# A change to a kernel

A Trainium2 kernel in raw Bass. Each change is traced through the code before it is run; then its result is given, and at the end why.

## The inputs

From the reference program:

~~~python
kernel_name = 'mk_conv_seq_d4_conv_nchw512_r4_b485a4'
~~~

The reference program's inputs, by name, type and shape:

~~~text
x: float32 [2, 128, 16, 16]
L0_conv_gamma: float32 [128]
L0_conv_beta: float32 [128]
L0_conv_wq: float32 [128, 128]
L0_conv_bq: float32 [128]
L0_conv_wk: float32 [128, 128]
L0_conv_bk: float32 [128]
L0_conv_wv: float32 [128, 128]
L0_conv_bv: float32 [128]
L0_conv_wp: float32 [128, 128]
L0_conv_bp: float32 [128]
L1_conv_Wq: float32 [16, 128]
L1_conv_bq: float32 [16]
L1_conv_Wk: float32 [16, 128]
L1_conv_bk: float32 [16]
L1_conv_Wv: float32 [128, 128]
L1_conv_bv: float32 [128]
L1_conv_gamma_pam: float32 [1]
L1_conv_gamma_cam: float32 [1]
L2_conv_Wq: float32 [192, 128]
L2_conv_Wk: float32 [192, 128]
L2_conv_Wv: float32 [128, 128]
L2_conv_Wout: float32 [128, 128]
L2_conv_bout: float32 [128]
L3_conv_norm_g: float32 [128, 1, 1]
L3_conv_q_w: float32 [128, 128]
L3_conv_q_dw: float32 [128, 1, 3, 3]
L3_conv_k_w: float32 [128, 128]
L3_conv_k_dw: float32 [128, 1, 3, 3]
L3_conv_v_w: float32 [128, 128]
L3_conv_v_dw: float32 [128, 1, 3, 3]
L3_conv_out_w: float32 [128, 128]
L3_conv_out_norm_g: float32 [128, 1, 1]
L3_conv_ff_g1: float32 [128, 1, 1]
L3_conv_ff_w1: float32 [256, 128]
L3_conv_ff_g2: float32 [256, 1, 1]
L3_conv_ff_w2: float32 [128, 256]
~~~

## The kernel

This version passes the check below. Parts that the changes do not touch are left out, as marked.

~~~python
import concourse.bass as bass
from concourse import mybir
from contextlib import ExitStack
NB = 2
C = 128
H = W = 16
N = H * W
NT = N // 128
CQ = C // 8
HEADS, D = 8, 16
QUAD = 32
HG = C // QUAD
NG = HEADS // HG
EMB = 64
HID = 2 * C
TAPS = 9
# ... lines 17 to 36 left out
def build(nc, x, pack_a, pack_b, pack_c, taps, out):
# ... lines 38 to 41 left out
    with ExitStack() as ctx:
        def sb(name, shape):
            return ctx.enter_context(nc.sbuf_tensor(name, shape, fp32))
# ... lines 45 to 52 left out
        def A(name):
            return wa[:, at_a[name][0]:at_a[name][1]]
        def B(name):
            return wb[:, at_b[name][0]:at_b[name][1]]
        def K(name):
            return wc[:, at_c[name][0]:at_c[name][1]]
        ident = A("ident")
        tapw = sb("tapw", [128, TAPS * C])
        convw = sb("convw", [128, TAPS, C])
        wg = sb("wg", [128, 3 * C])
        wpvT = sb("wpvT", [128, C])
        bias0 = sb("bias0", [128, 1])
# ... lines 65 to 70 stand in the diff
        w2g = sb("w2g", [128, 2, C])
        warm = sb16("warm", [128, 512])
        gelu_first = sb("gelu_first", [128, 1])
        mhalf = sb("mhalf", [128, 4])
        def per_batch(name, shape):
            return [sb(f"{name}_{b}", shape) for b in range(NB)]
        x0 = per_batch("x0", [128, N])
        st0 = per_batch("st0", [128, 6])
        mv0 = sb("mv0", [128, NB, 2])
        gs0 = sb("gs0", [128, NB, 2])
        nm0, ve0, rstd0, a0, nb0 = (sb(name, [128, NB]) for name in ("nm0", "ve0", "rstd0", "a0", "nb0"))
# ... lines 82 to 114 left out
        x3, xc3 = per_batch("x3", [128, N]), per_batch("xc3", [128, N])
# ... lines 116 to 118 left out
        rs3 = per_batch("rs3", [128, 4, NT])
        fsh = [per_batch(f"fsh{dx}", [128, H + 2, W]) for dx in range(3)]
        vacc = per_batch("vacc", [128, H, W])
        vprod = [p2[n // NT][:, n % NT, :].rearrange("p (h w) -> p h w", h=H) for n in range(TAPS - 1)]
# ... lines 123 to 125 left out
        ek, ekT = per_batch("ek", [128, N]), per_batch("ekT", [128, NT, C])
        v3 = per_batch("v3", [128, NT, C])
        mq, sq, rq = (per_batch(n, [128, NT, HEADS]) for n in ("mq", "sq", "rq"))
# ... lines 129 to 137 stand in the diff
        LA, LB, LC, LD = (bank[6], bank[4]), (bank[3], bank[7]), (bank[2], bank[0]), (bank[5], bank[1])
        STEPS = NB * HEADS
        def head_of(u):
# ... lines 141 to 143 left out
        CENTRE_FIRST = [(0, 0), (0, -1)] + [(dy, dx) for dy in (-1, 0, 1) for dx in (-1, 0, 1) if (dy, dx) not in ((0, 0), (0, -1))]
        def tap(name, dy, dx):
            return K(name)[:, 3 * (dy + 1) + dx + 1:3 * (dy + 1) + dx + 2]
# ... lines 147 to 149 left out
        NAMES = """a2_in warm_set vec a_in x0_in x1_in b_in c_in tap_in zeroed mhalf_set wg_done conv_w wpv_p wpv_w bias0_w gbv_w outw_c w1g_w w1c_w
            w2g_w w1m_p w2m_p w2c_w gin0_d g0_p ve0_d rstd0_d hn0_d q0_p k0_p v0_p q0_d k0_d v0_d s0_p max0_d e0_d
            rs0_d t0_p pT0_d rb0_p rb0_d pv0_p x1_d qk1_p v1_p q1_d k1_d v1_d s1_p max1_d e1_d rs1_d t1_p
# ... lines 153 to 160 stand in the diff
        @block.sync
        def _(sp):
            sp.dma_start(x0[0][:, :], x[0].rearrange("c h w -> c (h w)")).then_inc(s["x0_in"], 16)
# ... lines 164 to 169 left out
            for part in range(PARTS):
                for n, places in enumerate((slice(PARTS * part, min(PARTS * (part + 1), PAIRS)), slice(part, PAIRS, PARTS))):
                    if part < PARTS - 1:
                        sp.wait_ge(s["part_d"], 2 * part + n + 1)
                    else:
                        sp.wait_ge(s["parts_d"], n + 1)
                    rows = stacks_dram[n].rearrange("h d j n -> (h d) j n")[:, places, :]
                    copies = len(range(PAIRS)[places])
                    sp.dma_start(rows, parts2[n][:, part:part + 1, :].broadcast_to([128, copies, N])).then_inc(s["spilled"], 16)
            sp.wait_ge(s["spilled"], 16 * 2 * PARTS)
# ... lines 180 to 182 left out
            for b in range(NB):
                sp.wait_ge(s["y_d"], b + 1)
                sp.dma_start(out[b].rearrange("c h w -> c (h w)"), y[b][:, :]).then_inc(s["stored"], 16)
            sp.wait_ge(s["stored"], 16 * NB)
        @block.gpsimd
        def _(pool):
# ... lines 189 to 192 left out
            for b in range(NB):
                nc.gpsimd.memset(v2[b][:, :, :], 0.0).then_inc(s["v2_zeroed"], 1)
# ... lines 195 to 202 left out
            nc.gpsimd.tensor_scalar(w1g[:, :], K("w1T"), A("ff_g1"), 1.0, ALU.mult, ALU.mult).then_inc(s["w1g_w"], 1)
# ... lines 204 to 222 left out
            def v_sums(first, last):
                def stage(b):
                    for n in range(first, last):
                        (oy, ox), (iy, ix) = shifted(*CENTRE_FIRST[n])
                        pool.wait_ge(s["vprod_d"], TAPS * b + n + 1)
                        if n > 1:
                            pool.wait_ge(s["vsum_d"], (TAPS - 1) * b + n - 1)
                        nc.gpsimd.tensor_add(vacc[b][:, oy, ox], vacc[b][:, oy, ox], vprod[n - 1][:, iy, ix]).then_inc(s["vsum_d"], 1)
                return stage
            def rs2_widen(b):
                pool.wait_ge(s["rs2_d"], b + 1)
                nc.gpsimd.tensor_copy(rsx2[b][:, :, :, :], rsum2[b][:, :, :].unsqueeze(3).broadcast_to([128, NT, HEADS, D])).then_inc(s["rsx2_d"], 1)
# ... lines 235 to 238 left out
        def _(act):
# ... lines 240 to 245 left out
            def k0_evac(b):
                act.wait_ge(s["k0_p"], b + 1)
                nc.scalar.activation(k0[b][:, :], bank[4 * b + 1][:, 0:N], ACT.Identity, bias=A("bk0")).then_inc(s["k0_d"], 1)
            def v0_evac(b):
                act.wait_ge(s["v0_p"], b + 1)
                nc.scalar.activation(v0[b][:, :, :], tiles(bank[4 * b + 2], 4)[:, 0:NT, :], ACT.Copy).then_inc(s["v0_d"], 1)
            def exps0(b):
                exps(b, bank[4 * b + 3], p0, nmax[b][:, 0:NT], psums[b][:, 0:NT], s["max0_d"], s["e0_d"])
            def p0T_evac(b):
                act.wait_ge(s["t0_p"], b + 1)
                nc.scalar.activation(pT0[b][:, :, :], tiles(bank[4 * b]), ACT.Copy).then_inc(s["pT0b_d"], 1)
            def rb0_evac(b):
                act.wait_ge(s["rb0_p"], b + 1)
                nc.scalar.activation(rb0[b][:, :], bank[4 * b + 1][:, 0:N], ACT.Copy).then_inc(s["rb0_d"], 1)
            def k1_evac(b):
                act.wait_ge(s["qk1_p"], b + 1)
                nc.scalar.activation(k1[b][:, :], bank[4 * b][QUAD:2 * QUAD, 0:N], ACT.Identity, bias=A("bk1")[0:QUAD, :]).then_inc(s["k1_d"], 1)
            def v1_evac(b):
                act.wait_ge(s["v1_p"], b + 1)
                nc.scalar.activation(v1[b][:, :, :], tiles(bank[4 * b + 3], 4)[:, 0:NT, :], ACT.Copy, scale=A("gpam")).then_inc(s["v1_d"], 1)
            def exps1(b):
                exps(b, bank[4 * b + 2], p1, nmax[b][:, NT:2 * NT], psums[b][:, NT:2 * NT], s["max1_d"], s["e1_d"])
            def p1T_evac(b):
                act.wait_ge(s["t1_p"], b + 1)
                nc.scalar.activation(pT1[b][:, :, :], tiles(bank[4 * b]), ACT.Copy).then_inc(s["pT1b_d"], 1)
            def rb1_evac(b):
                act.wait_ge(s["rb1_p"], b + 1)
                nc.scalar.activation(rb1[b][:, :], bank[4 * b + 1][:, 0:N], ACT.Copy).then_inc(s["rb1_d"], 1)
# ... lines 274 to 286 stand in the diff
                act.wait_ge(s["v2_zeroed"], b + 1)
                heads = tiles(bank[4 * b + 2], 4)[:, 0:NT, :].rearrange("p t (i e d) -> p t i e d", i=HG, e=NG)
                padded = v2[b][:, :, :].rearrange("p t (g i e d) -> p t g i e d", g=NG, i=HG, e=NG)
                for g in range(NG):
                    nc.scalar.activation(padded[:, :, g, :, g, :], heads[:, :, :, g, :], ACT.Copy).then_inc(s["v2_d"], 1)
# ... lines 292 to 299 left out
            def head_evac(u):
# ... lines 301 to 303 left out
                nc.scalar.activation(pT2[u % PT2_RING][:, :, :], tiles(bank[4 + u % T2_BANKS]), ACT.Copy).then_inc(s["pT2o_d"], 1)
            def rb2_evac(b):
                act.wait_ge(s["rb2_p"], b + 1)
                nc.scalar.activation(rb2[b][:, :], LA[b][:, 0:N], ACT.Copy).then_inc(s["rb2_d"], 1)
            def rs2_widen(b):
                act.wait_ge(s["rs2_d"], b + 1)
                nc.scalar.activation(rsx2[b][:, :, :, :], rsum2[b][:, :, :].unsqueeze(3).broadcast_to([128, NT, HEADS, D]),
                                     ACT.Copy).then_inc(s["rsx2_d"], 1)
            def shift_edges(b):
                act.wait_ge(s["f_d"], b + 1)
                act.wait_ge(s["zeroed"], 3 * NB)
                nc.scalar.activation(fsh[0][b][:, 1:H + 1, 1:W], fsh[1][b][:, 1:H + 1, 0:W - 1], ACT.Copy).then_inc(s["f0_d"], 1)
                nc.scalar.activation(fsh[2][b][:, 1:H + 1, 0:W - 1], fsh[1][b][:, 1:H + 1, 1:W], ACT.Copy).then_inc(s["f2_d"], 1)
            def v_products(first, last):
                def stage(b):
                    act.wait_ge(s["v1x1_p"], b + 1)
                    act.wait_ge(s["t2_p"], STEPS)
                    for n in range(first, last):
                        if b and n:
                            act.wait_ge(s["vsum_d"], n)
                        dst = vprod[n - 1] if n else vacc[b][:, :, :]
                        nc.scalar.activation(dst, LC[b][:, 0:N].rearrange("p (h w) -> p h w", h=H), ACT.Copy,
                                             scale=tap("vdw", *CENTRE_FIRST[n])).then_inc(s["vprod_d"], 1)
                return stage
# ... lines 328 to 330 left out
            def k_exp(b):
# ... lines 332 to 334 left out
            def ekT_evac(b):
                act.wait_ge(s["ekT_p"], b + 1)
                nc.scalar.activation(ekT[b][:, :, :], tiles(LB[b], 4)[:, 0:NT, :], ACT.Copy).then_inc(s["ekT_d"], 1)
            def v3_evac(b):
                act.wait_ge(s["v3_p"], b + 1)
                nc.scalar.activation(v3[b][:, :, :], tiles(LD[b], 4)[:, 0:NT, :], ACT.Copy).then_inc(s["v3_d"], 1)
            def qT_evac(b):
                act.wait_ge(s["qT_p"], b + 1)
                nc.scalar.activation(qT[b][:, :], LB[b][:, 0:N], ACT.Copy).then_inc(s["qT_d"], 1)
# ... lines 344 to 352 stand in the diff
            def gelu(b):
                act.wait_ge(s["rs5_d"], b + 1)
                act.wait_ge(s["h_p"], b + 1)
                for t in range(NT):
                    nc.scalar.activation(h3[b][:, t, :], tiles(LD[b])[:, t, :], ACT.Gelu,
                                         scale=rs3[b][:, 2, t:t + 1]).then_inc(s["h_d"], 1)
# ... lines 359 to 367 stand in the diff
                for n, src in enumerate((q2[1], k2[1])):
                    nc.scalar.activation(parts2[n][:, 0, :], src[:, :], ACT.Copy).then_inc(s["part_d"], 1)
            def second_parts(b):
# ... lines 371 to 377 stand in the diff
            for u in range(STEPS + LAG):
                if u >= LAG and (u - LAG) % 2:
                    head_evac(u - LAG)
                if u < STEPS:
                    head_exps(u)
                if u == 0:
# ... lines 384 to 395 stand in the diff
            counts = {}
            def vec_done(name):
                counts.setdefault(name, []).append(sum(len(c) for c in counts.values()) + 1)
            def vec_at(name, nth):
                return counts[name][nth - 1]
            def vec_last(name):
                return counts[name][-1]
            def norm_stats(b, n, src, ready, ve_d, count):
                for t in range(NT):
                    dve.wait_ge(ready, count(t))
                    nc.vector.bn_stats(st3[b][:, n, t, :], src(t)).then_inc(s["vec"], 1)
                    vec_done("st")
                dve.wait_ge(s["vec"], vec_last("st"))
                for t in range(NT):
                    nc.vector.bn_aggr(mv3[b][:, n, t, :], st3[b][:, n, t, :]).then_inc(s["vec"], 1)
                    vec_done("mv")
                dve.wait_ge(s["vec"], vec_last("mv"))
                nc.vector.tensor_scalar_add(ve3[b][:, n, :], mv3[b][:, n, :, 1], EPS_LN).then_inc(ve_d, 1)
            def row_max(b, scores, ready, nm, max_d):
                dve.wait_ge(ready, b + 1)
                nc.vector.tensor_reduce(nm, tiles(scores), AX.X, ALU.max, negate=True).then_inc(max_d, 1)
# ... lines 417 to 421 left out
            for b in range(NB):
                dve.wait_ge(s["vec"], vec_at("st0", b + 1))
                nc.vector.bn_aggr(mv0[:, b, :], st0[b][:, :]).then_inc(s["vec"], 1)
                vec_done("mv0")
            for b in range(NB):
                dve.wait_ge(s["vec"], vec_at("mv0", b + 1))
                nc.vector.scalar_tensor_tensor(mv0[:, b, 1:2], mv0[:, b, 0:1], mv0[:, b, 0:1], mv0[:, b, 1:2],
                                               ALU.mult, ALU.add).then_inc(s["gin0_d"], 1)
            dve.wait_ge(s["g0_p"], 1)
            nc.vector.tensor_copy(gs0[:, :, :].rearrange("p b m -> p (b m)"), bank[0][:, 0:2 * NB]).then_inc(s["vec"], 1)
            vec_done("g0")
            dve.wait_ge(s["vec"], vec_at("g0", 1))
            nc.vector.scalar_tensor_tensor(nm0[:, :], gs0[:, :, 0], -1.0, gs0[:, :, 0], ALU.mult, ALU.mult).then_inc(s["vec"], 1)
            vec_done("nm0")
            dve.wait_ge(s["vec"], vec_at("nm0", 1))
            nc.vector.scalar_tensor_tensor(ve0[:, :], gs0[:, :, 1], EPS_GN, nm0[:, :], ALU.add, ALU.add).then_inc(s["ve0_d"], 1)
            dve.wait_ge(s["rstd0_d"], 1)
            nc.vector.tensor_scalar_mul(a0[:, :], rstd0[:, :], A("gamma")).then_inc(s["vec"], 1)
            vec_done("a0")
            dve.wait_ge(s["vec"], vec_at("a0", 1))
            for b in range(NB):
                nc.vector.scalar_tensor_tensor(nb0[:, b:b + 1], a0[:, b:b + 1], gs0[:, b, 0:1], A("beta"),
                                               ALU.mult, ALU.subtract).then_inc(s["vec"], 1)
                vec_done("nb0")
            for b in range(NB):
                dve.wait_ge(s["vec"], vec_at("nb0", b + 1))
                nc.vector.tensor_scalar(hn0[b][:, :], x0[b][:, :], a0[:, b:b + 1], nb0[:, b:b + 1],
                                        ALU.mult, ALU.subtract).then_inc(s["hn0_d"], 1)
            dve.wait_ge(s["wpv_p"], 1)
            nc.vector.tensor_copy(wpvT[:, :], bank[3][:, 0:C]).then_inc(s["wpv_w"], 1)
            nc.vector.tensor_add(bias0[:, :], bank[3][:, C:C + 1], A("bp0")).then_inc(s["bias0_w"], 1)
            def q0_evac(b):
                dve.wait_ge(s["q0_p"], b + 1)
                nc.vector.tensor_scalar(q0[b][:, :], bank[4 * b][:, 0:N], A("bq0"), float(C) ** -0.5,
                                        ALU.add, ALU.mult).then_inc(s["q0_d"], 1)
            def xb0_sum(b):
                dve.wait_ge(s["bias0_w"], 1)
                nc.vector.tensor_scalar_add(xb0[b][:, :], x0[b][:, :], bias0[:, :]).then_inc(s["vec"], 1)
# ... lines 460 to 465 left out
            def p0T_evac(b):
                dve.wait_ge(s["t0_p"], b + 1)
                nc.vector.tensor_copy(pT0[b][:, :, :], tiles(bank[4 * b])).then_inc(s["pT0_d"], 1)
            def centre_ff_1(b):
                dve.wait_ge(s["w1m_p"], 1)
                nc.vector.tensor_sub(w1c[:, :], w1g[:, :], bank[6][:, 0:HID]).then_inc(s["w1c_w"], 1)
            def centre_ff_2(b):
                dve.wait_ge(s["w2m_p"], 1)
# ... lines 474 to 479 stand in the diff
                nc.vector.tensor_mul(t0[b][:, :], bank[4 * b + 2][:, 0:N], rb0[b][:, :]).then_inc(s["vec"], 1)
                vec_done("n0")
                dve.wait_ge(s["vec"], vec_at("n0", b + 1))
                dve.wait_ge(s["vec"], vec_at("xb0", b + 1))
                nc.vector.tensor_add(x1[b][:, :], t0[b][:, :], xb0[b][:, :]).then_inc(s["x1_d"], 1)
            def q1_evac(b):
                dve.wait_ge(s["qk1_p"], b + 1)
                nc.vector.tensor_scalar_add(q1[b][:, :], bank[4 * b][0:QUAD, 0:N], A("bq1")[0:QUAD, :]).then_inc(s["q1_d"], 1)
            def xb1_sum(b):
                if b == 0:
                    nc.vector.tensor_mul(gbv[:, :], A("gpam"), A("bv1")).then_inc(s["gbv_w"], 1)
                    dve.wait_ge(s["gbv_w"], 1)
                dve.wait_ge(s["x1_d"], b + 1)
                nc.vector.tensor_scalar_add(xb1[b][:, :], x1[b][:, :], gbv[:, :]).then_inc(s["vec"], 1)
# ... lines 494 to 499 left out
            def p1T_evac(b):
                dve.wait_ge(s["t1_p"], b + 1)
                nc.vector.tensor_copy(pT1[b][:, :, :], tiles(bank[4 * b])).then_inc(s["pT1_d"], 1)
            def embedding_evac(b):
                dve.wait_ge(s["emb_p"], 1)
                nc.vector.tensor_scalar(qe2[:, :], bank[5][:, 0:N], D ** -0.5, None, ALU.mult).then_inc(s["vec"], 1)
                vec_done("qe2")
                nc.vector.tensor_copy(ke2[:, :], bank[5][:, N:2 * N]).then_inc(s["emb_d"], 1)
            def pam_sum(b):
                dve.wait_ge(s["pv1_p"], b + 1)
                dve.wait_ge(s["rb1_d"], b + 1)
                nc.vector.tensor_mul(t1[b][:, :], bank[4 * b + 3][:, 0:N], rb1[b][:, :]).then_inc(s["vec"], 1)
                vec_done("n1")
                dve.wait_ge(s["vec"], vec_at("n1", b + 1))
                dve.wait_ge(s["vec"], vec_at("xb1", b + 1))
                nc.vector.tensor_add(pam[b][:, :], t1[b][:, :], xb1[b][:, :]).then_inc(s["pam_d"], 1)
            def centre_outw(b):
                dve.wait_ge(s["c_in"], 16)
                nc.vector.tensor_scalar(outwc[:, :], K("outwT"), 0.5, None, ALU.mult).then_inc(s["vec"], 1)
                vec_done("outw_half")
                dve.wait_ge(s["vec"], vec_at("outw_half", 1))
                nc.vector.reduce_sum(outws[:, 0:1], outwc[:, :], AX.X).then_inc(s["vec"], 1)
                vec_done("outw_sum")
                dve.wait_ge(s["vec"], vec_at("outw_sum", 1))
                nc.vector.tensor_scalar(outws[:, 1:2], outws[:, 0:1], -1.0 / C, None, ALU.mult).then_inc(s["vec"], 1)
                vec_done("outw_neg")
                dve.wait_ge(s["vec"], vec_at("outw_neg", 1))
                nc.vector.tensor_scalar_add(outwc[:, :], outwc[:, :], outws[:, 1:2]).then_inc(s["outw_c"], 1)
# ... lines 528 to 593 left out
            def k_taps(b, first=0, last=TAPS):
# ... lines 595 to 615 left out
                dve.wait_ge(s["vec"], vec_at("kc", b + 1))
# ... lines 617 to 627 left out
            def q_max(b):
                dve.wait_ge(s["q3_p"], b + 1)
                q = tiles(LA[b], 4)[:, 0:NT, :].rearrange("p t (h d) -> p t h d", h=HEADS)
                nc.vector.tensor_reduce(mq[b][:, :, :], q, AX.X, ALU.max).then_inc(s["vec"], 1)
                vec_done("mq")
                dve.wait_ge(s["vec"], vec_at("mq", b + 1))
                nc.vector.tensor_tensor(qs[b][:, :, :, :], q, heads(mq, b), ALU.subtract).then_inc(s["qs_d"], 1)
            def q_norm(b):
# ... lines 636 to 638 left out
                dve.wait_ge(s["vec"], vec_at("sq", b + 1))
                nc.vector.reciprocal(rq[b][:, :, :], sq[b][:, :, :]).then_inc(s["vec"], 1)
                vec_done("rq")
                dve.wait_ge(s["vec"], vec_at("rq", b + 1))
                nc.vector.tensor_tensor(qn[b][:, :, :, :], eq[b][:, :, :, :], heads(rq, b), ALU.mult).then_inc(s["qn_d"], 1)
            def k_sums(b):
# ... lines 645 to 647 left out
                dve.wait_ge(s["vec"], vec_at("rkr", b + 1))
                nc.vector.tensor_scalar(rsk[b][:, 1:2], rsk[b][:, 0:1], D ** -0.5, None, ALU.mult).then_inc(s["vec"], 1)
                vec_done("rk")
            def context(b):
                dve.wait_ge(s["ctx_p"], b + 1)
                dve.wait_ge(s["vec"], vec_at("rk", b + 1))
                nc.vector.scalar_tensor_tensor(cm[b][:, :], LC[b][:, 0:C], rsk[b][:, 1:2], K("headmask"),
                                               ALU.mult, ALU.mult).then_inc(s["cm_d"], 1)
            def silu(b):
                dve.wait_ge(s["th_d"], b + 1)
                nc.vector.scalar_tensor_tensor(s3[b][:, :], th[b][:, :], 1.0, LA[b][:, 0:N],
                                               ALU.add, ALU.mult).then_inc(s["s3_d"], 1)
# ... lines 660 to 682 stand in the diff
                    nc.vector.tensor_sub(rest2[n][:, :], src[:, :], parts2[n][:, 0, :]).then_inc(s["rest_d"], 1)
            def third_parts(b):
                for n in range(2):
                    dve.wait_ge(s["part_d"], n + 3)
                    nc.vector.tensor_sub(parts2[n][:, 2, :], rest2[n][:, :], parts2[n][:, 1, :]).then_inc(s["parts_d"], 1)
            between = {8: head_sums, 12: o2_norm, 13: x3_sum, 14: x3_stats, 16: f_norm}
            for u in range(STEPS + LAG):
# ... lines 690 to 699 left out
                if u in between:
                    between[u](0)
            for stage, b in ((head_sums, 1), (k_taps_0, 0), (k_taps_3, 0), (o2_norm, 1), (k_taps_6, 0), (x3_sum, 1), (x3_stats, 1),
                             (k_taps_8, 0), (f_norm, 1), (q_max, 0), (k_sums, 0), (k_taps_0, 1), (q_norm, 0), (k_taps_3, 1),
# ... lines 704 to 710 stand in the diff
            def spread(dst, rows, width=128):
                return nc.tensor.transpose(dst, rows, ident)
            def transposes(dst, src, done, ready=None, count=0):
                for t in range(NT):
                    if ready is not None:
                        pe.wait_ge(ready, count + t + 1)
                    for i in range(NT):
                        last = nc.tensor.transpose(tiles(dst)[:, i, t * 128:(t + 1) * 128],
                                                   src[:, t, i * 128:(i + 1) * 128], ident)
# ... lines 720 to 732 left out
            nc.tensor.matmul(bank[3][:, C:C + 1], A("wpT0"), A("bv0"), start=True, stop=True).then_inc(s["wpv_p"], 1)
            keep_clock(2, bank[7])
            def q0_product(b):
                pe.wait_ge(s["hn0_d"], b + 1)
                nc.tensor.matmul(bank[4 * b][:, 0:N], A("wqT0"), hn0[b][:, :], start=True, stop=True).then_inc(s["q0_p"], 1)
            def k0_product(b):
                nc.tensor.matmul(bank[4 * b + 1][:, 0:N], A("wkT0"), hn0[b][:, :], start=True, stop=True).then_inc(s["k0_p"], 1)
# ... lines 740 to 745 left out
            def scores0(b):
# ... lines 747 to 749 left out
                for t in range(NT):
                    last = nc.tensor.matmul(tiles(bank[4 * b + 3])[:, t, :], q0[b][:, t * 128:(t + 1) * 128], k0[b][:, :],
                                            start=True, stop=True)
                last.then_inc(s["s0_p"], 1)
            def ff_mean_1(b):
                pe.wait_ge(s["c_in"], 16)
                pe.wait_ge(s["w1g_w"], 1)
                pe.wait_ge(s["e1_d"], NT * NB)
                nc.tensor.matmul(bank[6][:, 0:HID], K("cmean"), w1g[:, :], start=True, stop=True).then_inc(s["w1m_p"], 1)
            def ff_mean_2(b):
# ... lines 760 to 767 stand in the diff
                for t in range(NT):
                    last = spread(bank[4 * b + 1][:, t * 128:(t + 1) * 128], rs[b][:, t:t + 1].broadcast_to([128, 128]))
                last.then_inc(rb_p, 1)
# ... lines 771 to 795 left out
            def embedding(b):
                for n, we in enumerate(("wqe", "wke")):
                    last = nc.tensor.matmul(bank[5][:, n * N:(n + 1) * N], B(we)[0:EMB, :], B("emb")[0:EMB, :], start=True, stop=True)
                last.then_inc(s["emb_p"], 1)
            def p1_transposes(b):
                transposes(bank[4 * b], p1[b], s["t1_p"], s["e1_d"], NT * b)
            def scale1(b):
                pe.wait_ge(s["rs1_d"], b + 1)
                if b == 1:
                    pe.wait_ge(s["emb_d"], 1)
# ... lines 806 to 812 left out
            def pam_transposes(b):
                pe.wait_ge(s["pam_d"], b + 1)
                for t in range(NT):
                    last = nc.tensor.transpose(bank[4 * b][:, t * C:(t + 1) * C], pam[b][:, t * 128:(t + 1) * 128], ident)
# ... lines 817 to 821 left out
                                            start=(t == 0), stop=(t == NT - 1))
                last.then_inc(s["cen_p"], 1)
            def ce_transpose(b):
                pe.wait_ge(s["ce_d"], b + 1)
                if b == 1:
                    pe.wait_ge(s["w2c_w"], 2)
                nc.tensor.transpose(bank[4 * b + 2][:, 0:C], ce[b][:, :], ident).then_inc(s["ceT_p"], 1)
            def co_product(b):
                pe.wait_ge(s["ceT_d"], b + 1)
                nc.tensor.matmul(bank[4 * b + 3][:, 0:N], ceT[b][:, :], pam[b][:, :], start=True, stop=True).then_inc(s["co_p"], 1)
            def qk2(b):
                pe.wait_ge(s["x2_d"], b + 1)
# ... lines 834 to 839 stand in the diff
                last.then_inc(s["v2_p"], 1)
            for stage, b in ((q0_product, 0), (k0_product, 0), (q0_product, 1), (k0_product, 1), (scores0, 0), (scores0, 1),
                             (v0_product, 0), (v0_product, 1), (p0_transposes, 0), (scale0, 0), (p0_transposes, 1), (scale0, 1), (mix0, 0),
                             (mix0, 1),
                             (qk1_product, 0), (v1_product, 0), (qk1_product, 1), (scores1, 0), (scores1, 1), (v1_product, 1),
                             (embedding, 0),
# ... lines 846 to 852 stand in the diff
                if u < S2_BANKS:
                    pe.wait_ge((s["q2_d"], s["k2_d"], s["v2_d"])[u], (1, 1, NG)[u])
# ... lines 855 to 890 left out
            def keep_before_rb6(b):
# ... lines 892 to 894 left out
            def column_spread(dst, rows, done):
                for t in range(NT):
                    last = spread(dst[:, t * 128:(t + 1) * 128], rows(t))
                last.then_inc(done, 1)
            def rb2_spread(b):
                pe.wait_ge(s["rsx2_d"], b + 1)
                pe.wait_ge(s["v2_d"], NG * NB)
                column_spread(LA[b], lambda t: rsx2[b][:, t, :, :].rearrange("p h d -> p (h d)"), s["rb2_p"])
            def w2_out(b):
                pe.wait_ge(s["o2_d"], b + 1)
                nc.tensor.matmul(LA[b][:, 0:N], B("wout"), o2[b][:, :], start=True, stop=True).then_inc(s["w2_p"], 1)
            def x3_transposes(b):
                pe.wait_ge(s["x3_d"], b + 1)
                for t in range(NT):
                    last = nc.tensor.transpose(LA[b][:, t * C:(t + 1) * C], x3[b][:, t * 128:(t + 1) * 128], ident)
                last.then_inc(s["x3T_p"], 1)
# ... lines 911 to 916 stand in the diff
                nc.tensor.matmul(LB[b][:, 0:N], wg[:, 0:C], fsh[1][b][:, 1:H + 1, :].rearrange("p h w -> p (h w)"),
                                 start=True, stop=True).then_inc(s["k1x1_p"], 1)
            def conv(j, first, last):
                def stage(b):
                    pe.wait_ge(s["conv_w"], TAPS)
# ... lines 922 to 939 left out
            def v_transposes(b):
                pe.wait_ge(s["vsum_d"], (TAPS - 1) * (b + 1))
# ... lines 942 to 951 left out
            def ctx_product(b):
# ... lines 953 to 956 left out
                last.then_inc(s["ctx_p"], 1)
            def q_transposes(b):
                pe.wait_ge(s["qn_d"], b + 1)
                pe.wait_ge(s["ekT_d"], b + 1)
                for t in range(NT):
                    last = nc.tensor.transpose(LB[b][:, t * 128:(t + 1) * 128],
                                               qn[b][:, t, :, :].rearrange("p h d -> p (h d)"), ident)
                last.then_inc(s["qT_p"], 1)
            def o3_product(b):
                pe.wait_ge(s["cm_d"], b + 1)
                pe.wait_ge(s["qT_d"], b + 1)
                nc.tensor.matmul(LA[b][:, 0:N], cm[b][:, :], qT[b][:, :], start=True, stop=True).then_inc(s["o3_p"], 1)
            def y_products(b):
                pe.wait_ge(s["outw_c"], 1)
                pe.wait_ge(s["s3_d"], b + 1)
                for t in range(NT):
# ... lines 973 to 1001 stand in the diff
                if u < STEPS:
                    head_scores(u)
                if u == 0:
                    v2_product(1)
# ... lines 1006 to 1011 left out
                if u in between:
                    between[u](0)
            for stage, b in ((k_1x1, 0), (v_1x1, 0), (last_mix, 1), (rb2_spread, 1), (conv(0, 0, 5), 0), (w2_out, 1),
                             (conv(0, 5, 8), 0), (x3_transposes, 1), (conv(0, 8, TAPS), 0), (conv(1, 0, 7), 0),
                             (rb3_spread, 1), (conv(1, 7, TAPS), 0), (v_1x1, 1), (k_1x1, 1), (conv(0, 0, TAPS), 1),
                             (ek_transposes, 0), (conv(1, 0, TAPS), 1), (v_transposes, 0), (q_transposes, 0),
# ... lines 1018 to 1026 stand in the diff
    f = np.float32
    nf = nt = EMB // 4
    ln_x = np.concatenate([np.array([-2.0], f), np.log2(np.arange(1, H * nf, dtype=f))])
# ... lines 1030 to 1035 left out
    freq = np.broadcast_to(freq[:, :, None], (2 * nf, H, W))
    time = np.broadcast_to(time[:, None, :], (2 * nt, H, W))
# ... lines 1038 to 1089 left out
~~~

## The check

Each version is built for the chip and then run in the instruction-level simulator with its race detector on. The run must end, and the outputs must be finite and agree with the reference within bounds. A version can fail by a data race, a semaphore race, a deadlock, NaN or inf, wrong values, a read of memory that it has not written, or a refusal by the build. The simulator fills memory that was never written with NaN and refuses most reads of bytes that still belong to an earlier tile. The race detector takes semaphore waits and drains, with what follows from them, as order. Queue order serves between TensorE's matmuls and transposes, except in the row-tile case below; on another engine it does not order a compute instruction's write after an earlier compute instruction's read, whatever the distance. It also counts as data races, when nothing orders them, two engines on one PSUM bank and 32-partition quadrant, reads included; two matmuls from different row tiles of one tiling mode into one bank and quadrant; and two Pool instructions in which different Q7 cores both read or both write the same 16 partitions, the cores being counted from each operand's start partition. A wait on an engine's compute instruction covers its earlier compute instructions. Most reads of SBUF or PSUM bytes last written under another tensor's name are refused, padding included.

## Change 1, to the kernel above

~~~diff
--- before.py
+++ after.py
@@ -65,6 +65,7 @@
         gbv = sb("gbv", [128, 1])
         outwc = sb("outwc", [128, C])
         outws = sb("outws", [128, 2])
+        outwgT, outwg = sb("outwgT", [128, C]), sb("outwg", [128, C])
         w1c = sb("w1c", [128, HID])
         w1g = sb("w1g", [128, HID])
         w2c = sb("w2c", [128, 2, C])
@@ -129,9 +130,10 @@
         qs, eq, qn = (per_batch(n, [128, NT, HEADS, D]) for n in ("qs", "eq", "qn"))
         qT, cm = per_batch("qT", [128, N]), per_batch("cm", [128, C])
         th, s3 = per_batch("th", [128, N]), per_batch("s3", [128, N])
-        ycg, x4a, x4 = per_batch("ycg", [128, N]), per_batch("x4a", [128, N]), per_batch("x4", [128, N])
+        x3T, x4T, yT = (per_batch(n, [128, NT, C]) for n in ("x3T", "x4T", "yT"))
+        x4 = per_batch("x4", [128, N])
         h3, hT3 = per_batch("h3", [128, NT, HID]), per_batch("hT3", [128, 2, N])
-        rb4, fo, y = per_batch("rb4", [128, N]), per_batch("fo", [128, N]), per_batch("y", [128, N])
+        y = per_batch("y", [128, N])
         bank = [ctx.enter_context(nc.psum_tensor(f"bank{i}", [128, 512], fp32)) for i in range(8)]
         def tiles(t, n=NT):
             return t[:, :].rearrange("p (t c) -> p t c", t=n)
@@ -153,8 +155,8 @@
             pT1_d pT0b_d pT1b_d rb1_p rb1_d pv1_p pam_d pamT_p pamT_d cen_p min_d ce_d ceT_p ceT_d co_p x2_d q2_p k2_p v2_p
             q2_d k2_d v2_d s2_p e2_d t2_p pT2e_d pT2o_d pv2_p rs2_d qh2_d rsx2_d f0_d f2_d rb2_p rb2_d o2_d w2_p
             x3_d x3T_p ve3_d rs3_d mean3_p xc3_d rb3_p f_d k3m_d ek_d ekT_p ekT_d v3_d qs_d eq_d qn_d qT_p qT_d
-            ctx_p cm_d o3_p th_d s3_d yc_p yT_p ycg_d ve4_d rs4_d rb4_p x4_d x4T_p ve5_d rs5_d h_p h_d ve6_d
-            rs6_d rb6_p rb6_d hT_p hT_d ff_p y_d emb_p emb_d v2_zeroed table_set stored part_d rest_d parts_d spilled
+            ctx_p cm_d o3_p th_d s3_d yg_p yT_p x3T_d ve4_d rs4_d x4_d x4T_d x4t_p ve5_d rs5_d h_p h_d ve6_d
+            rs6_d hT_p hT_d ff_p yT_d yt_p y_d outwgT_w outwg_p outwg_w emb_p emb_d v2_zeroed table_set stored part_d rest_d parts_d spilled
             stacks0_in stacks1_in max2_d k1x1_p v1x1_p vprod_d vsum_d v3_p q3_p""".split()
         s = {n: sem(n) for n in NAMES}
         block = ctx.enter_context(nc.Block())
@@ -274,13 +276,16 @@
             def pamT_evac(b):
                 act.wait_ge(s["pamT_p"], b + 1)
                 nc.scalar.activation(pamT[b][:, :, :], tiles(bank[4 * b], 4)[:, 0:NT, :], ACT.Copy).then_inc(s["pamT_d"], 1)
+            def outwg_evac(b):
+                act.wait_ge(s["outwg_p"], 1)
+                nc.scalar.activation(outwg[:, :], bank[6][:, 0:C], ACT.Copy).then_inc(s["outwg_w"], 1)
             def energy_exp(b):
                 act.wait_ge(s["min_d"], b + 1)
                 nc.scalar.activation(ce[b][:, :], bank[4 * b + 1][:, 0:C], ACT.Exp, bias=cmin[b][:, :], scale=-1.0,
                                      accum_out=csum[b][:, :]).then_inc(s["ce_d"], 1)
             for stage, b in ((k0_evac, 0), (k0_evac, 1), (exps0, 0), (exps0, 1), (v0_evac, 0), (rb0_evac, 0), (v0_evac, 1), (p0T_evac, 1),
                              (rb0_evac, 1), (k1_evac, 0), (v1_evac, 0), (k1_evac, 1), (exps1, 0), (exps1, 1), (v1_evac, 1), (rb1_evac, 0),
-                             (p1T_evac, 1), (rb1_evac, 1), (pamT_evac, 0), (pamT_evac, 1), (energy_exp, 0), (energy_exp, 1)):
+                             (p1T_evac, 1), (rb1_evac, 1), (pamT_evac, 0), (pamT_evac, 1), (energy_exp, 0), (energy_exp, 1), (outwg_evac, 0)):
                 stage(b)
             def v2_evac(b):
                 act.wait_ge(s["v2_p"], b + 1)
@@ -344,9 +349,12 @@
             def o3_tanh(b):
                 act.wait_ge(s["o3_p"], b + 1)
                 nc.scalar.activation(th[b][:, :], LA[b][:, 0:N], ACT.Tanh, scale=0.5).then_inc(s["th_d"], 1)
-            def yc_evac(b):
-                act.wait_ge(s["yc_p"], b + 1)
-                nc.scalar.activation(ycg[b][:, :], LC[b][:, 0:N], ACT.Copy, scale=A("out_norm_g")).then_inc(s["ycg_d"], 1)
+            def x3T_evac(b):
+                act.wait_ge(s["ve3_d"], b + 1)
+                nc.scalar.activation(x3T[b][:, :, :], tiles(LA[b], 4)[:, 0:NT, :], ACT.Copy).then_inc(s["x3T_d"], 1)
+            def x4_evac(b):
+                act.wait_ge(s["x4t_p"], b + 1)
+                nc.scalar.activation(x4[b][:, :], LA[b][:, 0:N], ACT.Copy).then_inc(s["x4_d"], 1)
             def gelu_table(b):
                 act.wait_ge(s["mhalf_set"], 1)
                 nc.scalar.activation(gelu_first[:, :], mhalf[:, 0:1], ACT.Gelu).then_inc(s["table_set"], 1)
@@ -359,9 +367,9 @@
             def hT_evac(b):
                 act.wait_ge(s["hT_p"], b + 1)
                 nc.scalar.activation(hT3[b][:, :, :], tiles(LC[b]), ACT.Copy).then_inc(s["hT_d"], 1)
-            def rb6_evac(b):
-                act.wait_ge(s["rb6_p"], b + 1)
-                nc.scalar.activation(rb4[b][:, :], LB[b][:, 0:N], ACT.Copy).then_inc(s["rb6_d"], 1)
+            def y_evac(b):
+                act.wait_ge(s["yt_p"], b + 1)
+                nc.scalar.activation(y[b][:, :], LB[b][:, 0:N], ACT.Copy).then_inc(s["y_d"], 1)
             def first_parts(b):
                 act.wait_ge(s["q2_d"], NB)
                 act.wait_ge(s["k2_d"], NB)
@@ -371,7 +379,7 @@
                 for n in range(2):
                     act.wait_ge(s["rest_d"], n + 1)
                     nc.scalar.activation(parts2[n][:, 1, :], rest2[n][:, :], ACT.Copy).then_inc(s["part_d"], 1)
-            between = {11: rb2_evac, 17: shift_edges}
+            between = {11: rb2_evac, 15: x3T_evac, 17: shift_edges}
             v2_evac(0)
             first_parts(1)
             second_parts(1)
@@ -384,12 +392,12 @@
                     v2_evac(1)
                 if u in between:
                     between[u](0)
-            for stage, b in ((rs2_widen, 1), (v_products(0, 4), 0), (rb2_evac, 1), (v_products(4, TAPS), 0), (k_exp, 0),
+            for stage, b in ((rs2_widen, 1), (v_products(0, 4), 0), (rb2_evac, 1), (v_products(4, TAPS), 0), (x3T_evac, 1), (k_exp, 0),
                              (shift_edges, 1), (v_products(0, 2), 1), (q_exp, 0), (v_products(2, TAPS), 1), (ekT_evac, 0),
                              (qT_evac, 0), (v3_evac, 0),
                              (k_exp, 1), (q_exp, 1), (ekT_evac, 1), (v3_evac, 1), (qT_evac, 1), (o3_tanh, 0),
-                             (o3_tanh, 1), (gelu_table, 1), (yc_evac, 0), (yc_evac, 1), (gelu, 0), (gelu, 1), (hT_evac, 0),
-                             (hT_evac, 1), (rb6_evac, 0), (rb6_evac, 1)):
+                             (o3_tanh, 1), (gelu_table, 1), (x4_evac, 0), (x4_evac, 1), (gelu, 0), (gelu, 1), (hT_evac, 0),
+                             (hT_evac, 1), (y_evac, 0), (y_evac, 1)):
                 stage(b)
         @block.vector
         def _(dve):
@@ -474,6 +482,7 @@
                 for j in range(2):
                     nc.vector.scalar_tensor_tensor(w2c[:, j, :], bank[6][:, HID:HID + C], -0.5, w2g[:, j, :],
                                                    ALU.mult, ALU.add).then_inc(s["w2c_w"], 1)
+                nc.vector.tensor_scalar(outwgT[:, :], bank[6][:, HID + C:HID + 2 * C], A("out_norm_g"), None, ALU.mult).then_inc(s["outwgT_w"], 1)
             def x1_sum(b):
                 dve.wait_ge(s["pv0_p"], b + 1)
                 dve.wait_ge(s["rb0_d"], b + 1)
@@ -660,23 +669,22 @@
             def y_stats(b):
                 norm_stats(b, 1, lambda t: tiles(LD[b], 4)[:, t, :], s["yT_p"], s["ve4_d"], lambda t: b + 1)
             def x4_sum(b):
-                dve.wait_ge(s["rb4_p"], b + 1)
-                dve.wait_ge(s["ycg_d"], b + 1)
-                nc.vector.tensor_mul(x4a[b][:, :], LB[b][:, 0:N], ycg[b][:, :]).then_inc(s["vec"], 1)
-                vec_done("x4a")
-                dve.wait_ge(s["vec"], vec_at("x4a", b + 1))
-                nc.vector.tensor_add(x4[b][:, :], x4a[b][:, :], x3[b][:, :]).then_inc(s["x4_d"], 1)
+                dve.wait_ge(s["rs4_d"], b + 1)
+                dve.wait_ge(s["yg_p"], b + 1)
+                dve.wait_ge(s["x3T_d"], b + 1)
+                for t in range(NT):
+                    nc.vector.scalar_tensor_tensor(x4T[b][:, t, :], tiles(LC[b], 4)[:, t, :], rs3[b][:, 1, t:t + 1], x3T[b][:, t, :],
+                                                   ALU.mult, ALU.add).then_inc(s["x4T_d"], 1)
             def x4_stats(b):
-                norm_stats(b, 2, lambda t: tiles(LA[b], 4)[:, t, :], s["x4T_p"], s["ve5_d"], lambda t: b + 1)
+                norm_stats(b, 2, lambda t: x4T[b][:, t, :], s["x4T_d"], s["ve5_d"], lambda t: NT * b + t + 1)
             def h_stats(b):
                 norm_stats(b, 3, lambda t: h3[b][:, t, :], s["h_d"], s["ve6_d"], lambda t: NT * b + t + 1)
             def y_sum(b):
                 dve.wait_ge(s["ff_p"], b + 1)
-                dve.wait_ge(s["rb6_d"], b + 1)
-                nc.vector.tensor_mul(fo[b][:, :], LA[b][:, 0:N], rb4[b][:, :]).then_inc(s["vec"], 1)
-                vec_done("fo")
-                dve.wait_ge(s["vec"], vec_at("fo", b + 1))
-                nc.vector.tensor_add(y[b][:, :], fo[b][:, :], x4[b][:, :]).then_inc(s["y_d"], 1)
+                dve.wait_ge(s["rs6_d"], b + 1)
+                for t in range(NT):
+                    nc.vector.scalar_tensor_tensor(yT[b][:, t, :], tiles(LA[b], 4)[:, t, :], rs3[b][:, 3, t:t + 1], x4T[b][:, t, :],
+                                                   ALU.mult, ALU.add).then_inc(s["yT_d"], 1)
             def rests(b):
                 for n, src in enumerate((q2[1], k2[1])):
                     dve.wait_ge(s["part_d"], n + 1)
@@ -704,7 +712,7 @@
                              (k_taps_6, 1), (k_taps_8, 1),
                              (q_max, 1), (context, 0), (k_sums, 1), (q_norm, 1), (context, 1), (silu, 0), (silu, 1),
                              (y_stats, 0), (y_stats, 1),
-                             (x4_sum, 0), (x4_sum, 1), (x4_stats, 0), (x4_stats, 1), (h_stats, 0), (h_stats, 1), (y_sum, 0), (y_sum, 1)):
+                             (x4_sum, 0), (x4_stats, 0), (x4_sum, 1), (x4_stats, 1), (h_stats, 0), (h_stats, 1), (y_sum, 0), (y_sum, 1)):
                 stage(b)
         @block.tensor
         def _(pe):
@@ -760,8 +768,13 @@
                 pe.wait_ge(s["w2g_w"], 2)
                 pe.wait_ge(s["w1c_w"], 1)
                 for j in range(2):
-                    last = nc.tensor.matmul(bank[6][:, HID:HID + C], K("cmean"), w2g[:, j, :], start=(j == 0), stop=(j == 1))
-                last.then_inc(s["w2m_p"], 1)
+                    nc.tensor.matmul(bank[6][:, HID:HID + C], K("cmean"), w2g[:, j, :], start=(j == 0), stop=(j == 1))
+                pe.wait_ge(s["outw_c"], 1)
+                nc.tensor.transpose(bank[6][:, HID + C:HID + 2 * C], outwc[:, :], ident).then_inc(s["w2m_p"], 1)
+            def outwg_transpose(b):
+                pe.wait_ge(s["w2c_w"], 2)
+                pe.wait_ge(s["outwgT_w"], 1)
+                nc.tensor.transpose(bank[6][:, 0:C], outwgT[:, :], ident).then_inc(s["outwg_p"], 1)
             def p0_transposes(b):
                 transposes(bank[4 * b], p0[b], s["t0_p"], s["e0_d"], NT * b)
             def row_scale(b, rs, rb_p):
@@ -834,6 +847,7 @@
                 for n, (wx, done) in enumerate((("wqx", s["q2_p"]), ("wkx", s["k2_p"]))):
                     nc.tensor.matmul(bank[4 * b + n][:, 0:N], B(wx), x2[b][:, :], start=True, stop=True).then_inc(done, 1)
             def v2_product(b):
+                pe.wait_ge(s["outwg_w"], 1)
                 for t in range(NT):
                     last = nc.tensor.matmul(bank[4 * b + 2][:, t * C:(t + 1) * C], x2[b][:, t * 128:(t + 1) * 128], B("wv2"),
                                             start=True, stop=True)
@@ -846,7 +860,7 @@
                              (p1_transposes, 0), (scale1, 0), (p1_transposes, 1), (mix1, 0), (scale1, 1), (mix1, 1),
                              (pam_transposes, 0), (ff_mean_1, 0), (energy, 0), (pam_transposes, 1), (ff_mean_2, 0), (energy, 1),
                              (ce_transpose, 0), (co_product, 0),
-                             (ce_transpose, 1), (co_product, 1), (qk2, 0), (v2_product, 0), (qk2, 1)):
+                             (ce_transpose, 1), (outwg_transpose, 0), (co_product, 1), (qk2, 0), (v2_product, 0), (qk2, 1)):
                 stage(b)
             def head_scores(u):
                 b, h = head_of(u)
@@ -911,6 +925,7 @@
                 nc.tensor.matmul(LB[b][:, 0:N], K("cmean"), x3[b][:, :], start=True, stop=True).then_inc(s["mean3_p"], 1)
             def rb3_spread(b):
                 pe.wait_ge(s["rs3_d"], b + 1)
+                pe.wait_ge(s["x3T_d"], b + 1)
                 column_spread(LA[b], lambda t: rs3[b][:, 0, t:t + 1].broadcast_to([128, 128]), s["rb3_p"])
             def k_1x1(b):
                 pe.wait_ge(s["f_d"], b + 1)
@@ -973,29 +988,36 @@
                     last = nc.tensor.matmul(LD[b][:, t * C:(t + 1) * C], s3[b][:, t * 128:(t + 1) * 128], outwc[:, :],
                                             start=True, stop=True)
                 last.then_inc(s["yT_p"], 1)
-                nc.tensor.matmul(LC[b][:, 0:N], outwc[:, :], s3[b][:, :], start=True, stop=True).then_inc(s["yc_p"], 1)
-            def rb4_spread(b):
-                pe.wait_ge(s["rs4_d"], b + 1)
-                column_spread(LB[b], lambda t: rs3[b][:, 1, t:t + 1].broadcast_to([128, 128]), s["rb4_p"])
+                pe.wait_ge(s["outwg_w"], 1)
+                for t in range(NT):
+                    last = nc.tensor.matmul(LC[b][:, t * C:(t + 1) * C], s3[b][:, t * 128:(t + 1) * 128], outwg[:, :],
+                                            start=True, stop=True)
+                last.then_inc(s["yg_p"], 1)
+            def x4_transposes(b):
+                for t in range(NT):
+                    pe.wait_ge(s["x4T_d"], NT * b + t + 1)
+                    last = nc.tensor.transpose(LA[b][:, t * 128:(t + 1) * 128], x4T[b][:, t, :], ident)
+                last.then_inc(s["x4t_p"], 1)
             def h_products(b):
                 pe.wait_ge(s["x4_d"], b + 1)
                 pe.wait_ge(s["w1c_w"], 1)
-                for t in range(NT):
-                    last = nc.tensor.transpose(LA[b][:, t * C:(t + 1) * C], x4[b][:, t * 128:(t + 1) * 128], ident)
-                last.then_inc(s["x4T_p"], 1)
                 for t in range(NT):
                     last = nc.tensor.matmul(tiles(LD[b])[:, t, :], x4[b][:, t * 128:(t + 1) * 128], w1c[:, :], start=True, stop=True)
                 last.then_inc(s["h_p"], 1)
             def h_transposes(b):
                 transposes(LC[b], h3[b], s["hT_p"], s["h_d"], NT * b)
-            def ff_product_0(b):
+            def ff_product(b):
                 pe.wait_ge(s["hT_d"], b + 1)
-                nc.tensor.matmul(LA[b][:, 0:N], w2c[:, 0, :], hT3[b][:, 0, :], start=True, stop=False)
-            def ff_product_1(b):
-                nc.tensor.matmul(LA[b][:, 0:N], w2c[:, 1, :], hT3[b][:, 1, :], start=False, stop=True).then_inc(s["ff_p"], 1)
-            def rb6_spread(b):
-                pe.wait_ge(s["rs6_d"], b + 1)
-                column_spread(LB[b], lambda t: rs3[b][:, 3, t:t + 1].broadcast_to([128, 128]), s["rb6_p"])
+                for t in range(NT):
+                    for j in range(2):
+                        last = nc.tensor.matmul(LA[b][:, t * C:(t + 1) * C], hT3[b][:, j, t * 128:(t + 1) * 128], w2c[:, j, :],
+                                                start=(j == 0), stop=(j == 1))
+                last.then_inc(s["ff_p"], 1)
+            def y_transposes(b):
+                for t in range(NT):
+                    pe.wait_ge(s["yT_d"], NT * b + t + 1)
+                    last = nc.tensor.transpose(LB[b][:, t * 128:(t + 1) * 128], yT[b][:, t, :], ident)
+                last.then_inc(s["yt_p"], 1)
             keep_in_heads = {10: 2, 11: 3}
             between = {11: rb2_spread, 13: w2_out, 14: x3_transposes, 16: rb3_spread}
             for u in range(STEPS + LAG):
@@ -1018,9 +1040,9 @@
                              (keep_before_v, 1), (ctx_product, 0), (ek_transposes, 1), (keep_before_v, 1), (v_transposes, 1),
                              (ctx_product, 1), (q_transposes, 1), (o3_product, 0),
                              (o3_product, 1), (y_products, 0), (y_products, 1), (keep_before_rb4, 1),
-                             (rb4_spread, 0), (rb4_spread, 1), (h_products, 0), (h_products, 1), (keep_before_rb6, 1),
+                             (x4_transposes, 0), (x4_transposes, 1), (h_products, 0), (h_products, 1), (keep_before_rb6, 1),
                              (h_transposes, 0), (h_transposes, 1),
-                             (ff_product_0, 0), (rb6_spread, 0), (ff_product_1, 0), (ff_product_0, 1), (rb6_spread, 1), (ff_product_1, 1)):
+                             (ff_product, 0), (ff_product, 1), (y_transposes, 0), (y_transposes, 1)):
                 stage(b)
 def _embedding():
     import numpy as np
~~~

### Trace

1. The diff in order.
   - Adds SBUF `outwgT`, `outwg` [128,C], `x3T`, `x4T`, `yT`; drops `ycg`, `x4a`, `rb4`, `fo`.
   - Renames semaphores (`yg_p`, `x3T_d`, `x4T_d`, `x4t_p`, `yT_d`, `yt_p`, `outwgT_w`, `outwg_p`, `outwg_w`).
   - ACT: `outwg_evac` reads bank 6 columns 0:128; `x3T_evac` reads LA; `x4_evac` reads LA; `y_evac` reads LB; the lists change to match.
   - DVE: `centre_ff_2` gains a read of bank 6 columns 384:512; `x4_sum`, `x4_stats` and `y_sum` work per 128-position tile on transposed layout; `x4_stats` 0 moves ahead of `x4_sum` 1.
   - PE: `ff_mean_2` gains a wait on `outw_c` and a transpose into bank 6 columns 384:512; new `outwg_transpose` into bank 6 columns 0:128; `v2_product` waits `outwg_w`; `rb3_spread` waits `x3T_d`; `y_products`, `x4_transposes`, `ff_product` and `y_transposes` are rewritten.

2. Space. Per partition: removed `ycg`, `x4a`, `rb4`, `fo` are 4 names × 2 batches × 1024 B = 8192 B. Added `x3T`, `x4T`, `yT` are 3 × 2 × 1024 = 6144 B, and `outwgT`, `outwg` are 2 × 512 = 1024 B. The total falls by 1024 B.

3. Bank 6 layout. `HID` is 256 and `C` is 128. `ff_mean_1` fills 0:256, `ff_mean_2` fills 256:384, the new transpose fills `HID + C:HID + 2 * C` = 384:512, ending exactly at the bank's 512 fp32. The two-matmul group closes with `stop=(j == 1)` before the transpose starts, so clearing written-bits spoils no open group. `w2m_p` now fires on the transpose, and TensorE matmuls complete in program order per the Trainium skill's page on TensorE, so it also covers the group.

4. Could the wait on `outw_c` in `ff_mean_2` hang? `centre_outw` on DVE produces it, after `c_in` and its own short chain. `centre_ff_2` waits for `w2m_p`, so `centre_outw` must precede `centre_ff_2` in the DVE stage list. That list is among lines 528 to 593, left out. No printed line decides it; nothing is rested on it.

5. Rest of the weight chain. DVE, in one stage, issues two `w2c` writes (`w2c_w` to 2) and then `outwgT` with `outwgT_w` +1. A DVE instruction with one PSUM tensor and a pointer scalar is legal. PE then waits:
   `pe.wait_ge(s["w2c_w"], 2)` and `pe.wait_ge(s["outwgT_w"], 1)`,
   and writes `bank[6][:, 0:C]`. ACT waits `outwg_p` and copies bank 6 to `outwg`. So `outwgT` is written before PE reads it.

6. Who else uses bank 6 at that moment? The PE list reads `(ce_transpose, 1), (outwg_transpose, 0), (co_product, 1)`. `ce_transpose(b)` writes `bank[4 * b + 2][:, 0:C]`. With b = 0 this is bank 2; with b = 1 it is bank 4·1+2 = 6, columns 0:128. The very next PE instruction of substance, the transpose in `outwg_transpose`, writes `bank[6][:, 0:C]`: the same 128 columns on the same 128 partitions.

7. Is the result of `ce_transpose(1)` evacuated in between? Its consumer is the copy to `ceT[1]`, announced by `ceT_d`. The only printed PE wait on it is `pe.wait_ge(s["ceT_d"], b + 1)` inside `co_product`, which comes after `outwg_transpose`. The copy's body is left out, but its engine follows: the ACT list up to `outwg_evac` is printed whole and holds no such stage, GpSimd cannot read PSUM, and TensorE cannot either, so it is VectorE. It has to read bank 6 columns 0:128 after `ceT_p` reaches 2.

8. Do the two waits of `outwg_transpose` cover that copy through VectorE's earlier work? The copy for b = 1 needs `ceT_p` = 2, which needs `ce_transpose(1)`, which for b = 1 waits `w2c_w` = 2. Both `w2c` increments lie in `centre_ff_2`, and the `outwgT` instruction follows them in the same stage. The copy for b = 1 must therefore stand later in the DVE queue than `centre_ff_2`, since earlier it would hang. So `outwgT_w` = 1 is incremented before that copy, and a wait on it orders nothing later.

   Values: after `ce_transpose(1)`, `ceT_p` = 2 and `w2c_w` = 2. `outwgT_w` reaches 1 without the copy having started. PE passes both waits with `ceT_d` possibly still 1.

   Hence the PE write and the VectorE read of bank 6, columns 0:128, all four quadrants, are unordered. Where the write wins, `ceT[1]` receives the transposed output weight instead of the exponentials. The Trainium skill's page on PSUM also lists a TensorE write with a VectorE read on one bank and quadrant as a collision.

9. The neighbours add to it. `outwg_evac` on ACT reads bank 6 after `outwg_p` with no wait on `ceT_d`, so ACT and VectorE can read one bank together. `ce_transpose(1)` waits `ce_d` and `w2c_w`, while the new DVE read of bank 6 columns 384:512 comes after the two `w2c_w` increments; whether `ce_d` happens to cover it depends on the hidden DVE order.

10. The tail, b = 0 and 1. `x3T_evac` waits `ve3_d`, after the statistics have finished reading LA, and `rb3_spread` waits `x3T_d` before overwriting LA. `x4_sum` waits `rs4_d`, `yg_p`, `x3T_d`. `x4_transposes` waits `x4T_d` 1, 2 for b = 0 and 3, 4 for b = 1; those DVE increments follow `silu`, which read LA. `x4_evac` reads LA ahead of `gelu` and `hT_evac` on ACT, so `hT_d` orders it before `ff_product` writes LA.

11. `h_products` overwrites LD after `x4_d`, which follows `x4T_d` and thus `y_stats`. `h_transposes` overwrites LC after `h_d`, downstream of `x4_sum`. In `ff_product` each group closes (j = 0, then j = 1) before the next tile starts, so no partial sum is lost. `y_evac` gives `y_d` once per batch, matching `y_d` ≥ b + 1 in the store. The tail shows no fault.

12. Weighing. The bank 6 overlap follows from printed lines alone and exists under every DVE order that can run. The hang of step 4 is only possible and would come first if real. Wrong values could result from the same overlap, but the race detector meets the unordered accesses themselves. The forecast is a data race on bank 6 between `outwg_transpose` and the `ceT[1]` copy.

Verdict before the run: it fails with a data race (chance of passing: 4 in 100).

### Result

The version failed with a data race.

~~~text
PsumBankConflict: PSUM bank conflict (core 0): PE WRITE(bank6) and the earlier DVE READ(bank6) both use PSUM bank 6, partitions 0-31, and nothing orders them: the earlier instruction is DVE instruction #59 and engine PE is only synchronized with DVE instructions through #58.
Prior Instruction I-561 : DVE TensorScalarPtr out=[dt.float32@outwgT_set:[[128, 128], [1, 128]]] in=[dt.float32@bank6_set+384:[[512, 128], [1, 128]], dt.float32@wa_set+141:[[785, 128], [1, 1]]] op0=AluOpType.mult reverse0=False op1=AluOpType.bypass reverse1=False apply_transpose=False is_tensor_scalar_addr=False is_scalar_tensor_tensor=False is_tensor_tensor_scan=False negate_second_output=False  update:S[outwgT_w]++1
Current Instruction I-999 :  PE Matmult wait:S[w2c_w]>=2 out=[dt.float32@bank6_set:[[512, 128], [1, 128]]] in=[dt.float32@wa_set+657:[[785, 128], [1, 128]], dt.float32@ce_1_set:[[128, 128], [1, 128]]] start_tensor_calc=True stop_tensor_calc=True is_transpose=True tile_size=(128, 128) tile_position=(0, 0)  update:S[ceT_p]++1
~~~

## Trying a fix

Step 9 names this pair: current I-999 is `ce_transpose(1)`, which after `ce_d` waits `w2c_w` ≥ 2, DVE #58. Prior I-561, DVE #59, reads bank 6 for `outwgT`. Wait on its `outwgT_w` instead. Step 8's separate race needs `ceT_d` = 2 before `outwg_transpose`.

~~~diff
--- before.py
+++ after.py
@@ -775,4 +775,5 @@
                 pe.wait_ge(s["w2c_w"], 2)
                 pe.wait_ge(s["outwgT_w"], 1)
+                pe.wait_ge(s["ceT_d"], NB)
                 nc.tensor.transpose(bank[6][:, 0:C], outwgT[:, :], ident).then_inc(s["outwg_p"], 1)
             def p0_transposes(b):
@@ -838,5 +839,5 @@
                 pe.wait_ge(s["ce_d"], b + 1)
                 if b == 1:
-                    pe.wait_ge(s["w2c_w"], 2)
+                    pe.wait_ge(s["outwgT_w"], 1)
                 nc.tensor.transpose(bank[4 * b + 2][:, 0:C], ce[b][:, :], ident).then_inc(s["ceT_p"], 1)
             def co_product(b):
~~~

`outwgT_w` covers DVE #59 and the earlier `w2c` reads. `ceT_d` ≥ 2 puts the `ceT[1]` copy before the second transpose and, through `outwg_p`, before `outwg_evac`. `co_product(1)` already needs that count, and the copy needs only the preceding PE stage, so no cycle appears. No space is added. The remaining risk is a tail fault or a value difference in the left-out lines that the first race hid. Chance of passing: 85 in 100.

The patched version passed the check.

The run passes both hunks together and shows no hang; it was not run on a chip. The patch cures the fault and keeps the whole change. The added wait on `ceT_d` was not tested alone, so its need is argued, not proven. The forecast's "the copy needs only the preceding PE stage" guessed at left-out VectorE lines; the copy also has its place in that queue.

## Why change 1 failed

The deciding rule is in the check: two engines on one PSUM bank and 32-partition quadrant are a data race when nothing orders them, reads included; the Trainium skill's PSUM page adds that two engines there at once raise `PSUM_COLLISION`, disjoint columns included, and colliding readers mostly get wrong data. Before the change, `w2c_w` ≥ 2 marked the last bank 6 reads of `centre_ff_2`, so it protected `ce_transpose(1)`. A chip would be harmed whenever the two overlap in time.

The trace in hindsight. The forecast of a data race on bank 6 was right, but its named pair, `outwg_transpose` against the `ceT[1]` copy, is not the reported one. Step 9 touched the reported pair and left it open: "whether `ce_d` happens to cover it depends on the hidden DVE order". The result settles that it does not. Step 12 ranked the pairs wrongly; `ce_transpose(1)` comes first on PE.

Steps 6 to 8 describe a second overlap that no run shows, with the copy's engine and place inferred from printed lines, since its own are left out; the patched version orders it through `ceT_d`. Step 4's possible hang did not occur. The tail of steps 10 and 11 stands unchanged in the patched version, which passed.

To carry over. When a change appends a PSUM read after the instruction whose semaphore frees the bank, check each later access to that bank and quadrant by another engine: its own wait, or what follows from earlier waits, must order it after the new last reader, even at disjoint columns.
